# A change to a kernel

A Trainium2 kernel in raw Bass. Each change is traced through the code before it is run; then its result is given, and at the end why.

## The inputs

The reference program's inputs, by name, type and shape:

~~~text
x: float32 [8, 256, 256]
ctx_1024: float32 [8, 256, 256]
mask_BxS2_if1: int32 [8, 256]
mask_Bx1xS2_ik0: int32 [8, 1, 256]
g_xattn: float32 [4]
g_ffn: float32 [4]
L0_xattn_Wq: float32 [256, 256]
L0_xattn_Wk: float32 [256, 256]
L0_xattn_Wv: float32 [256, 256]
L0_xattn_Wcq: float32 [256, 256]
L0_xattn_Wck: float32 [256, 256]
L0_xattn_Wcv: float32 [256, 256]
L0_xattn_gamma: float32 [256]
L0_xattn_beta: float32 [256]
L0_xattn_W1: float32 [256, 256]
L0_xattn_b1: float32 [256]
L0_ffn_router_W: float32 [256, 15]
L0_ffn_router_b: float32 [15]
L0_ffn_sW1: float32 [256, 256]
L0_ffn_sb1: float32 [256]
L0_ffn_sW2: float32 [256, 256]
L0_ffn_sb2: float32 [256]
L0_ffn_eW1: float32 [15, 256, 256]
L0_ffn_eb1: float32 [15, 256]
L0_ffn_eW2: float32 [15, 256, 256]
L0_ffn_eb2: float32 [15, 256]
L1_xattn_Wq: float32 [256, 256]
L1_xattn_bq: float32 [256]
L1_xattn_Wk: float32 [256, 256]
L1_xattn_bk: float32 [256]
L1_xattn_Wv: float32 [256, 256]
L1_xattn_bv: float32 [256]
L1_xattn_Wo: float32 [256, 256]
L1_xattn_bo: float32 [256]
L1_ffn_gate_w: float32 [8, 256]
L1_ffn_expert_gate: float32 [8, 704, 256]
L1_ffn_expert_up: float32 [8, 704, 256]
L1_ffn_expert_down: float32 [8, 256, 704]
L1_ffn_shared_gate: float32 [704, 256]
L1_ffn_shared_up: float32 [704, 256]
L1_ffn_shared_down: float32 [256, 704]
L2_xattn_Wq: float32 [256, 256]
L2_xattn_bq: float32 [256]
L2_xattn_Wk: float32 [256, 256]
L2_xattn_bk: float32 [256]
L2_xattn_Wv: float32 [256, 256]
L2_xattn_bv: float32 [256]
L2_xattn_Wo: float32 [256, 256]
L2_xattn_bo: float32 [256]
L2_ffn_ln_gamma: float32 [256]
L2_ffn_ln_beta: float32 [256]
L2_ffn_Wr: float32 [8, 256]
L2_ffn_W12: float32 [8, 2048, 256]
L2_ffn_W3: float32 [8, 256, 1024]
L3_xattn_ln_gamma: float32 [256]
L3_xattn_ln_beta: float32 [256]
L3_xattn_w_q: float32 [256, 1024]
L3_xattn_w_kv: float32 [256, 2048]
L3_xattn_w_out: float32 [1024, 256]
L3_xattn_b_out: float32 [256]
L3_xattn_gate: float32 [1]
L3_ffn_shared_up: float32 [1, 256, 1024]
L3_ffn_shared_down: float32 [1, 1024, 256]
L3_ffn_routed_up: float32 [8, 256, 1024]
L3_ffn_routed_down: float32 [8, 1024, 256]
L3_ffn_router_w: float32 [256, 8]
~~~

## The kernel

This version passes the check below. Parts that the changes do not touch are left out, as marked.

~~~python
from contextlib import ExitStack
import numpy as np
import concourse.bass as bass
from concourse import mybir
from concourse.alu_op_type import AluOpType as ALU
F32 = mybir.dt.float32
F32R = mybir.dt.float32r
BF16 = mybir.dt.bfloat16
I32 = mybir.dt.int32
ACT = mybir.ActivationFunctionType
AX = mybir.AxisListType
P = 128
B = 8
S = 256
D = 256
N = B * S
T = N // P
KC = D // P
TB = S // P
BS = 128
XROWS = 64 * BS
BIG = 3.0e38
# ... lines 23 to 58 left out
        v.tensor_scalar(dst[:, t, :], src[:, t, :], st["mv"][:, t, 0:1], st["rstd"][:, t:t + 1],
                        ALU.subtract, ALU.mult)
# ... lines 61 to 65 left out
class Alloc:
# ... lines 67 to 77 left out
    def sem(self, name):
        self.sems.append(self.nc.alloc_semaphore(f"{self.name}_{name}"))
        return self.sems[-1]
def result_rows(E, K):
    return (N * K + E * (BS - 1)) // BS * BS
def moe_phase(nc, G, name, layer, E, K, FC, CG, R, NS, NRAW, EARLY, PER, glu, func, shared, w_dram, rw_dram, rb_dram=None,
# ... lines 84 to 97 left out
    UW = (2 if glu else 1) * HC
    CW = KC * UW + CG * D
# ... lines 100 to 105 left out
    NGA = 4 if LATE and glu else 8
# ... lines 107 to 114 left out
    x, ident = G["x"], G["ident"]
    tg = G["tanh_g"][:, 4 + layer:5 + layer]
    with ExitStack() as ctx:
        M = Alloc(nc, ctx, name)
        sb, ps, sem = M.sb, M.ps, M.sem
# ... lines 120 to 123 left out
        p_k, slot_r = G["p_k"], G["slot_r"]
# ... lines 125 to 135 left out
        bn, mv = (early("bn", [P, T, 6]), early("mv", [P, T, 2])) if layer == 0 else (None, G["mv"])
# ... lines 137 to 139 left out
        nT = [early(f"nT{q}", [P, KC, P]) for q in range(2)]
# ... lines 141 to 161 left out
        if LATE:
            gath = [sb(f"gath{q}", [P, K, D]) for q in range(NGA)]
        else:
            gath = [whi[:, :, :].rearrange("p r c -> p (r c)")[:, K * D * q:K * D * (q + 1)].bitcast(F32).rearrange("p (k d) -> p k d", k=K)
# ... lines 166 to 172 left out
        loaded, var_ready, rstd_ready, stats, n_ready, nt_turned, nT_ready, lg_ready = (sem(s) for s in (
# ... lines 174 to 203 left out
        def up_cols(g, k):
            at = g * CW + k * UW
            return slice(at, at + UW)
        def down_cols(g, c):
            at = g * CW + KC * UW + c * D
# ... lines 209 to 214 left out
        with nc.Block() as block:
# ... lines 216 to 250 left out
            def _(pool):
                def split_piece(u):
                    src, hi_, lo_ = pieces[u]
                    cols = raw[u % NRAW][:, 0:src.shape[1]]
# ... lines 255 to 275 left out
                if LATE:
                    at, q = loads[-1]
# ... lines 278 to 515 left out
            def _(v):
                def bc_e(a):
                    return a[:, :].rearrange("p (t o) -> p t o", o=1).broadcast_to([P, T, E])
                def moments(g):
                    if layer == 0:
                        for t in range(8 * g, 8 * g + 8):
                            v.bn_stats(bn[:, t, :], x[:, t, :])
                        v.drain()
                        for t in range(8 * g, 8 * g + 8):
                            v.bn_aggr(mv[:, t, :], bn[:, t, :])
                        v.drain()
                    r8 = slice(8 * g, 8 * g + 8)
                    v.tensor_scalar(tmp[:, r8], mv[:, r8, 1], 1e-5, None, ALU.add).then_inc(var_ready, 1)
# ... lines 529 to 836 left out
def setup_phase(nc, G, I):
    with ExitStack() as ctx:
        A = Alloc(nc, ctx, "set")
        loaded = A.sem("loaded")
        before = A.sb("before", [P, P])
# ... lines 842 to 863 left out
    G = {
        "x": A.sb("x", [P, T, D]),
        "ident": A.sb("ident", [P, P]),
        "identr": A.sb("identr", [P, P], F32R),
        "before_bf": A.sb("before_bf", [P, P], BF16),
        "ones_bf": A.sb("ones_bf", [P, P], BF16),
# ... lines 870 to 872 left out
        "p_k": [A.sb(f"p_{k}", [P, T]) for k in range(3)],
        "slot_r": A.sb("slot_r", [P, T, 3], I32),
        "tanh_g": A.sb("tanh_g", [P, 8]),
        "mv": A.sb("mv", [P, T, 2]),
# ... lines 877 to 881 left out
def moe_layer(nc, G, I, layer, jobs=(), out=None):
# ... lines 883 to 937 left out
def load_split(nc, name, jobs, st_cols, loads=None, vector_first=None, scalar_first=None, pool_work=None):
    with ExitStack() as ctx:
        A = Alloc(nc, ctx, name)
# ... lines 941 to 984 left out
def wide_phase(nc, G, I, name, layer, K, rows, weights, w, inner, gate):
# ... lines 986 to 999 left out
    with ExitStack() as ctx:
        A = Alloc(nc, ctx, name)
        sb, ps, sem = A.sb, A.ps, A.sem
        hl = lambda n, shape: [sb(f"{n}_{h}", shape, F32R) for h in ("hi", "lo")]
        x, ident = G["x"], G["ident"]
        wq, wk, wv, wo = (w[n] for n in ("q", "k", "v", "o"))
        seen = sb("seen", [P, TB])
        tg, bo, gb, gate_sb = sb("tg", [P, 1]), sb("bo", [P, D]), sb("gb", [P, 2, D]), sb("gate", [P, 1])
        bn, mv = sb("bn", [P, T, 6]), sb("mv", [P, T, 2])
        root, root2, var, minus_half = (sb(n, [P, T]) for n in ("root", "root2", "var", "minus_half"))
        gath = sb("gath", [P, TB, K, D])
        QT, KT = hl("QT", [P, H, S]), hl("KT", [P, 8, S])
        V = hl("V", [P, TB, HD])
        n_sb = sb("n", [P, TB, D])
        nT, cT = hl("nT", [P, KC, S]), hl("cT", [P, KC, S])
# ... lines 1015 to 1022 left out
        loaded, tg_ready, cleared, c_in = (sem(n) for n in ("loaded", "tg_ready", "cleared", "c_in"))
        rows_in, rows_used, mv_ready, root_ready, biased, bo_ready = (
            sem(n) for n in ("rows_in", "rows_used", "mv_ready", "root_ready", "biased", "bo_ready"))
        s_ready, m_ready, e_done, r_done, n_done, t_ready, ph_done, pl_done, pv_done, oh_done, ol_done, out_ready = (
            sem(n) for n in ("s_ready", "m_ready", "e_done", "r_done", "n_done", "t_ready", "ph_done", "pl_done", "pv_done",
                             "oh_done", "ol_done", "out_ready"))
        n_ready, rd_ready, rd_hi, rd_done = (sem(n) for n in ("n_ready", "rd_ready", "rd_hi", "rd_done"))
        CUTS = [1, B - 1]
        PIECES = [*range(K), "stats", "means"]
        TAKE = dict(zip((*range(10 - 2 * (K - 1), 12, 2), 12, 13), PIECES))
# ... lines 1033 to 1045 left out
        def bc_t(a, n):
            return a.rearrange("p (o n) -> p o n", o=1).broadcast_to([P, TB, n])
        with nc.Block() as block:
            @block.sync
            def _(sp):
                def load_c(i, lo, nxt):
                    b = i + nxt
                    srcs = [G["ctxT"][h][b] if isinstance(b, int) else
                            G["ctxT"][h][bass.ds(sp.snap(b), 1)].rearrange("o p k s -> (o p) k s") for h in range(2)]
                    if not (isinstance(i, int) and i + nxt == 0):
                        wait_own(sp, rd_ready, i, lo, nxt - 1, "V1", 1, False)
                    for h in range(2):
                        sp.dma_start(cT[h][:, :, :].bitcast(F32), srcs[h]).then_inc(c_in, 16)
# ... lines 1059 to 1160 left out
            def _(act):
# ... lines 1162 to 1180 left out
                def round_(i, lo, turn, a, pos, kind, part):
                    bank = r_ps[pos % 2]
                    both = bank[:, :].rearrange("p (c s) -> p c s", c=2)
# ... lines 1184 to 1224 left out
            def _(v):
                def take_rows(b, piece):
                    tiles = range(TB * b, TB * b + TB)
                    if piece == 0:
                        v.wait_ge(rows_in, 16 * TB * K * (b + 1))
                    v.drain()
                    if piece == "stats":
                        for t in tiles:
                            ins = v.bn_stats(bn[:, t, :], x[:, t, :])
                    elif piece == "means":
                        for t in tiles:
                            ins = v.bn_aggr(mv[:, t, :], bn[:, t, :])
                        ins.then_inc(mv_ready, 1)
                    else:
                        for t in tiles:
                            ins = v.scalar_tensor_tensor(x[:, t, :], gath[:, t % TB, piece, :], G["p_k"][piece][:, t:t + 1], x[:, t, :], ALU.mult, ALU.add)
                        if piece == K - 1:
                            ins.then_inc(rows_used, 1)
# ... lines 1243 to 1267 left out
                def moments(b):
                    tiles = range(TB * b, TB * b + TB)
                    v.drain()
                    for t in tiles:
                        v.bn_stats(bn[:, t, :], x[:, t, :])
                    v.drain()
                    for t in tiles:
                        v.bn_aggr(G["mv"][:, t, :], bn[:, t, :])
                def residual(b, t, src):
                    if t == 0:
                        v.wait_ge(biased, b + 1)
                    xt = x[:, TB * b + t, :]
                    return v.scalar_tensor_tensor(xt, src, tg[:, 0:1], xt, ALU.mult, ALU.add)
                def round_(i, lo, a, pos, kind, part):
                    bank = r_ps[pos % 2]
                    both = bank[:, :].rearrange("p (c s) -> p c s", c=2)
# ... lines 1284 to 1289 left out
                    elif kind == "nT":
                        v.tensor_tensor(nT[1][:, part, :], bank[:, 0:S], nT[0][:, part, :].bitcast(F32), ALU.subtract).then_inc(rd_done, 1)
# ... lines 1292 to 1297 left out
                    elif kind == "kT":
                        v.tensor_tensor(KT[1][:, 2 * part:2 * part + 2, :], both, KT[0][:, 2 * part:2 * part + 2, :].bitcast(F32), ALU.subtract).then_inc(rd_done, 1)
                    else:
                        half = 512 * (kind == "V1")
                        v.tensor_tensor(V[1][:, part, half:half + 512], bank[:, :], V[0][:, part, half:half + 512].bitcast(F32), ALU.subtract).then_inc(rd_done, 1)
# ... lines 1303 to 1316 left out
                v.tensor_scalar(bo[:, :], bo[:, :], tg[:, :], None, ALU.mult).then_inc(bo_ready, 1)
# ... lines 1318 to 1347 left out
            def _(pool):
                def normalize(s):
                    pool.wait_ge(r_done, s + 1)
                    pool.tensor_tensor(p_sb[s % 4][:, :, :], p_sb[s % 4][:, :, :],
                                       ri[:, s % 4, :].rearrange("p (t o) -> p t o", o=1).broadcast_to([P, TB, S]), ALU.mult).then_inc(n_done, 1)
                def fetch(b, t):
                    if b > 0 and t == 0:
                        pool.wait_ge(rows_used, b)
                    for k in range(K):
                        pool.indirect_dma_start(out=gath[:, t, k, :], out_offset=None, in_=G["rows_y"][0:rows, :],
                                                in_offset=bass.IndirectOffsetOnAxis(ap=G["slot_r"][:, TB * b + t, k:k + 1], axis=0)
                                                ).then_inc(rows_in, 16)
                def roots(b, half):
                    r2 = slice(TB * b, TB * b + TB)
                    if half == 0:
                        pool.wait_ge(mv_ready, b + 1)
# ... lines 1364 to 1378 left out
                def norm(b, piece):
                    if piece == 0 and b == 1:
                        pool.wait_ge(rd_ready, FIRST.index(("nT", 1)) + 1)
                    elif piece == 0:
                        pool.wait_ge(rd_ready, PRO + (b - 2) * NRD + [r[1:] for r in BODY].index(("nT", 1)) + 1)
                    if piece < TB:
                        at = TB * b + piece
                        pool.tensor_scalar(n_sb[:, piece, :], x[:, at, :], mv[:, at, 0:1], root2[:, at:at + 1], ALU.subtract, ALU.mult)
                        pool.drain()
                    elif piece == TB:
                        pool.tensor_tensor(n_sb[:, :, :], n_sb[:, :, :], bc_t(gb[:, 0, :], D), ALU.mult)
                        pool.drain()
                    else:
                        pool.tensor_tensor(n_sb[:, :, :], n_sb[:, :, :], bc_t(gb[:, 1, :], D), ALU.add).then_inc(n_ready, 1)
                def add_bias(b):
                    pool.tensor_tensor(x_of(b), x_of(b), bc_t(bo[:, :], D), ALU.add).then_inc(biased, 1)
# ... lines 1395 to 1399 left out
                pool.drain().then_inc(cleared, 1)
# ... lines 1401 to 1406 left out
                pool.wait_ge(bo_ready, 1)
                for s in range(LEAD - 1):
                    normalize(s)
                for i in range(B):
                    for h in range(H):
# ... lines 1412 to 1416 left out
                        if i == 0 and h in (1, 2):
                            norm(1, 2 * h - 2)
                            norm(1, 2 * h - 1)
# ... lines 1420 to 1424 left out
                        if 0 < i < B - 1 and h in (0, 1):
                            norm(i + 1, 2 * h)
                            norm(i + 1, 2 * h + 1)
                        if h == 10:
                            add_bias(i)
def small_phase(nc, G, I, name, layer, K, rows, weights, w, mask, biases, rotary):
    H, dh, L = 16, 16, 8
    NS = B * H
    scale = 0.25
    NEG = -1.0e9 if rotary else -BIG
    QB = 384 if rotary else 512
    MC = 3 if rotary else 2
# ... lines 1437 to 1460 stand in the diff
        return 2 * b + 1 + ((kind == "k") == (b > 0))
    with ExitStack() as ctx:
        A = Alloc(nc, ctx, name)
        sb, ps, sem = A.sb, A.ps, A.sem
        hl = lambda n, shape: [sb(f"{n}_{h}", shape, F32R) for h in ("hi", "lo")]
        x, ident, identr = G["x"], G["ident"], G["identr"]
        wq, wk, wv, wo = (w[n] for n in ("q", "k", "v", "o"))
# ... lines 1468 to 1474 stand in the diff
        if rotary:
            cs = sb("cs", [P, TB, 3, 8])
            tri_f, tri, ident16 = sb("tri_f", [P, P]), sb("tri", [P, 2, P], BF16), sb("ident16", [P, P], BF16)
            bad, ok16, kq = sb("bad", [P, B, TB]), sb("ok16", [P, B, TB], BF16), sb("kq", [P, B, TB])
            dg, dgc = sb("dg", [P, B, TB, P], BF16), sb("dgc", [P, B, P], BF16)
            ind = sb("ind", [P, B, P])
            r1, r2, r3, r4 = (sb(f"turn{q}", [P, TB, D]) for q in range(4))
        n_sb = sb("n", [P, TB, D])
        nT, cT = hl("nT", [P, KC, S]), hl("cT", [P, KC, S])
        qf, kf = sb("qf", [P, TB, D]), sb("kf", [P, TB, D])
        qs, ks = (sb(n, [P, TB, H, 4, dh], F32R) for n in ("qs", "ks"))
        QT = [sb(f"QT{q}", [P, 2, H // 2, S], F32R) for q in range(2)]
        KT = [sb(f"KT{q}", [P, H // 2, S], F32R) for q in range(2)]
# ... lines 1488 to 1492 left out
        ri = sb("ri", [P, 16])
        o_sb = sb("o", [P, TB, D])
        OT = hl("OT", [P, 2, S])
        s_ps = [ps(f"s{q}", [P, 512]) for q in range(2)]
        t_ps = [ps(f"t{q}", [P, 512]) for q in range(2)]
        o_ps = [ps(f"o{q}", [P, 512]) for q in range(2)]
        r_ps = [ps(f"r{q}", [P, 512]) for q in range(2)]
        loaded, masks_in, tables_in, bo_in, c_in, row_in = (sem(n) for n in ("loaded", "masks_in", "tables_in", "bo_in", "c_in", "row_in"))
# ... lines 1501 to 1511 stand in the diff
            return bank[:, :].rearrange("p (c s) -> p c s", c=2)
        def rotate(e, b, kind, a1, a2):
            f = qf if kind == "q" else kf
            half = lambda y, i: y[:, :, :].rearrange("p t (h e d) -> p t h e d", e=2, d=8)[:, :, :, i, :]
            tab = lambda q, n: cs[:, :, q, :].rearrange("p t (o d) -> p t o d", o=1).broadcast_to([P, TB, n, 8])
            e.tensor_tensor(a1[:, :, :].rearrange("p t (h d) -> p t h d", d=8), f[:, :, :].rearrange("p t (h d) -> p t h d", d=8), tab(0, 32), ALU.mult)
# ... lines 1518 to 1521 left out
            if kind == "q":
                e.drain()
                for t in range(TB):
                    ins = e.tensor_scalar(f[:, t, :], f[:, t, :], kq[:, b, t:t + 1], None, ALU.mult)
            return ins
        def done(kind, b, part=0):
            return USED[(kind, b, part)]
        with nc.Block() as block:
            @block.sync
            def _(sp):
                def load_c(b):
                    if b > 0:
                        sp.wait_ge(rd_ready, POS[("v", b - 1, 0)] + 1)
                    for h in range(2):
# ... lines 1536 to 1544 stand in the diff
                            n = 4 * b + part
                            sp.wait_ge(mt_done, n + 1)
                            for e in range(2):
                                sp.dma_start(QT[b % 2][64 * e + 49:64 * e + 50, e, 2 * part:2 * part + 2, :].bitcast(F32),
                                             mT[n % 2][4 * e:4 * e + 4, :].bitcast(F32)).then_inc(row_in, 16)
                        if kind == "v" and b < B - 1:
                            load_c(b + 1)
            @block.tensor
            def _(pe):
                def scores(s):
                    b, h = divmod(s, H)
                    j = h // 4
                    if h % 4 == 0:
                        pe.wait_ge(rd_act, done("qT", b, j))
                        pe.wait_ge(rd_dve, done("kT", b, j))
                    if s == H:
                        pe.wait_ge(cleared, 2)
                    if s >= 2:
                        pe.wait_ge(m_done, s - 1)
                    bank, q, k = s_ps[s % 2], QT[b % 2], KT[b % 2]
                    if rotary:
# ... lines 1566 to 1572 left out
                    mm.then_inc(s_ready, 1)
                def shifted(s):
# ... lines 1575 to 1577 left out
                    if s >= 2:
                        pe.wait_ge(e_done, s - 1)
                    bank, q, k = t_ps[s % 2], QT[b % 2], KT[b % 2]
                    if rotary:
                        if s == 0:
                            pe.wait_ge(dg_done, 1)
# ... lines 1584 to 1590 left out
                    mm.then_inc(st_ready, 1)
                def values(s):
                    b, h = divmod(s, H)
                    g, half = h % 8, s // 8
                    if h == 0:
                        pe.wait_ge(rd_dve, done("v", b))
                    if g == 0 and half >= 2:
                        pe.wait_ge(on_done, half - 1)
# ... lines 1599 to 1604 left out
                    pe.wait_ge(e_done, s + 1)
# ... lines 1606 to 1610 left out
                    for i, (t, c, at) in enumerate(blocks):
                        mm = pe.matmul(out[:, t, g, :], p[:, at:at + P], v[:, c, h, :], start=(not rotary and g == 0 and i == 0),
                                       stop=(i == len(blocks) - 1), skip_group_check=True)
                    mm.then_inc(pv_done, 1)
                def project(bank, src, w_, swap=False):
                    for t in range(TB):
                        at = (1 - t if swap else t) * P
                        for k in range(KC):
                            mm = mm3(pe, bank[:, t * D:(t + 1) * D], [y[:, k, at:at + P] for y in src], [y[:, k, :] for y in w_],
                                     k == 0, k == KC - 1)
                    return mm
                def round_(kind, b, part):
                    pos = POS[(kind, b, part)]
                    bank = r_ps[pos % 2]
                    if pos >= 2:
                        before = ROUNDS[pos - 2][1:]
                        pe.wait_ge(rd_act if before[0] in ON_ACT else rd_dve, USED[before])
                    if kind == "nT":
                        pe.wait_ge(n_ready, b + 1)
                        for k in range(KC):
                            for t in range(TB):
                                mm = pe.transpose(bank[:, k * S + t * P:k * S + (t + 1) * P], n_sb[:, t, k * P:(k + 1) * P], ident[:, :])
                    elif kind == "q":
                        pe.wait_ge(rd_dve, done("nT", b))
                        mm = project(bank, nT, wq)
                    elif kind == "k":
                        pe.wait_ge(c_in, 32 * (b + 1))
                        mm = project(bank, cT, wk)
                    elif kind == "v":
# ... lines 1640 to 1646 stand in the diff
                            for t in range(TB):
                                at = c * S + (1 - t if kind == "qT" else t) * P
                                mm = pe.transpose(bank[:, at:at + P].bitcast(F32R), flat[:, t, (2 * part + c) * P:(2 * part + c + 1) * P], identr[:, :])
                    elif kind == "mt":
                        n = 4 * b + part
                        pe.wait_ge(mq_ready, n + 1)
                        mm = pe.transpose(bank[0:8, 0:P], mm_sb[n % 2][:, :, :, :].rearrange("p e a t -> p (e a t)"), ident[:, :])
                    elif kind == "OT":
                        pe.wait_ge(on_done, 2 * b + part + 1)
                        for t in range(TB):
                            mm = pe.transpose(bank[:, t * P:(t + 1) * P], o_sb[:, t, part * P:(part + 1) * P], ident[:, :])
                    else:
                        pe.wait_ge(rd_dve, done("OT", b, 1))
# ... lines 1660 to 1666 stand in the diff
                        pe.matmul(cnt[:, :, 1], G["ones_bf"][:, :], ok16[:, :, 0], start=False, stop=True, skip_group_check=True).then_inc(counted, 1)
                    if s == -8:
                        pe.wait_ge(cleared, 1)
                        if rotary:
                            pe.wait_ge(tri_ready, 1)
                    if rotary and s == -3:
                        pe.wait_ge(dg_done, 1)
                        for q in range(2):
                            pe.matmul(o_ps[q][:, :], G["ones_bf"][:, :], dgc[:, 4 * q:4 * q + 4, :], start=True, stop=True).then_inc(ind_ready, 1)
# ... lines 1676 to 1684 left out
            def _(act):
                def weights_of(s):
                    act.wait_ge(st_ready, s + 1)
                    if s >= 3:
                        act.wait_ge(pv_done, s - 2)
                    act.activation(p_sb[s % 3][:, :], t_ps[s % 2][:, 0:QB], ACT.Exp).then_inc(e_done, 1)
                def lay_hi(b, kind):
                    f, dst = (qf, qs) if kind == "q" else (kf, ks)
                    act.wait_ge(q_ready if kind == "q" else k_ready, b + 1)
                    if b > 0:
                        act.wait_ge(rd_ready, POS[(kind + "T", b - 1, 3)] + 1)
                    src = f[:, :, :].rearrange("p t (h d) -> p (t h) d", d=dh)
                    flat = dst[:, :, :, :, :].rearrange("p t h g d -> p (t h) g d")
                    src = src.rearrange("p n (o d) -> p n o d", o=1).broadcast_to([P, TB * H, 2, dh])
                    act.activation(flat[:, :, 0:2, :] if kind == "q" else flat[:, :, 0:3:2, :], src, ACT.Copy).then_inc(laid_hi, 1)
                def round_(kind, b, part):
                    pos = POS[(kind, b, part)]
                    bank = r_ps[pos % 2]
                    if kind == "nT":
                        act.wait_ge(rd_ready, pos + 1)
                        act.activation(nT[0][:, :, :], both(bank), ACT.Copy).then_inc(nT_hi, 1)
                    elif kind == "qT":
                        act.wait_ge(rd_ready, pos + 1)
                        if b >= 2:
                            act.wait_ge(st_ready, 16 * (b - 2) + 4 * part + 4)
# ... lines 1710 to 1712 left out
                    elif kind == "mt":
                        n = 4 * b + part
                        act.wait_ge(rd_ready, pos + 1)
# ... lines 1716 to 1718 left out
                        act.drain().then_inc(mt_done, 1)
                        act.drain().then_inc(rd_act, 1)
                    elif kind == "OT":
                        act.wait_ge(rd_ready, pos + 1)
                        act.activation(OT[0][:, part, :], bank[:, 0:S], ACT.Copy).then_inc(OT_hi, 1)
                act.dma_start(mi[:, :], mask).then_inc(masks_in, 16)
                if rotary:
                    act.dma_start(cs[:, :, :, :], I["rotary"]).then_inc(tables_in, 16)
                    act.dma_start(tri_f[:, :], I["causal"][:, 0, 0:P]).then_inc(tables_in, 16)
                act.dma_start(bo[:, :], weights["bo"].rearrange("(a d) -> a d", a=1).broadcast_to([P, D])).then_inc(bo_in, 16)
# ... lines 1729 to 1745 left out
            def _(v):
                def largest(s):
                    b, h = divmod(s, H)
                    n, e, a = s // 4, h % 2, h % 4 // 2
                    v.wait_ge(s_ready, s + 1)
                    if h % 4 == (3 if rotary else 0) and n >= 2:
                        v.wait_ge(rd_ready, POS[("mt", (n - 2) // 4, (n - 2) % 4)] + 1)
                    m = m3 if rotary else mm_sb[n % 2]
                    v.tensor_reduce(m[:, e, a, :], s_ps[s % 2][:, 0:QB].rearrange("p (c k) -> p c k", c=MC), AX.X, ALU.max).then_inc(m_done, 1)
                    if h % 4 == 3:
                        if rotary:
# ... lines 1757 to 1759 left out
                        v.drain().then_inc(mq_ready, 1)
                def lay_lo(b, kind):
                    f, dst = (qf, qs) if kind == "q" else (kf, ks)
                    v.wait_ge(laid_hi, turn_of(b, kind))
                    src = f[:, :, :].rearrange("p t (h d) -> p (t h) d", d=dh)
                    flat = dst[:, :, :, :, :].rearrange("p t h g d -> p (t h) g d")
                    lo, hi = (2, 0) if kind == "q" else (1, 0)
                    v.tensor_tensor(flat[:, :, lo, :], src, flat[:, :, hi, :].bitcast(F32), ALU.subtract).then_inc(laid_lo, 1)
                def normalize(half):
                    b, g = divmod(half, 2)
                    v.wait_ge(pv_done, 8 * half + 8)
                    if half >= 2:
                        v.wait_ge(rd_ready, POS[("OT", b - 1, g)] + 1)
                    o = o_ps[half % 2][:, 0:16 * (dh + 1)].rearrange("p (n c) -> p n c", c=dh + 1)
                    v.reciprocal(ri[:, :], o[:, :, dh])
                    v.drain()
                    out = o_sb[:, :, g * P:(g + 1) * P].rearrange("p t (h d) -> p t h d", d=dh)
# ... lines 1777 to 1799 stand in the diff
                    for t in tiles:
                        v.bn_stats(bn[:, t, :], x[:, t, :])
                    v.drain()
                    for t in tiles:
                        v.bn_aggr(G["mv"][:, t, :], bn[:, t, :])
                def round_(kind, b, part):
                    pos = POS[(kind, b, part)]
                    bank = r_ps[pos % 2]
                    if kind == "nT":
                        v.wait_ge(nT_hi, b + 1)
                        v.tensor_tensor(nT[1][:, :, :], both(bank), nT[0][:, :, :].bitcast(F32), ALU.subtract).then_inc(rd_dve, 1)
                    elif kind in ("q", "k"):
                        v.wait_ge(rd_ready, pos + 1)
                        f, j = (qf, 0) if kind == "q" else (kf, 1)
                        if b > 0:
                            v.wait_ge(laid_hi, turn_of(b - 1, kind))
                        v.scalar_tensor_tensor(f[:, :, :], both(bank), scale if kind == "q" else 1.0, bc_t(b3[:, j, :]), ALU.mult, ALU.add)
                        v.drain().then_inc(rd_dve, 1)
                        if rotary and b == 0 and kind == "q":
                            v.wait_ge(kq_done, 1)
                            rotate(v, 0, "q", r3, r4).then_inc(q_ready, 1)
                        elif rotary:
                            v.drain().then_inc(f_raw, 1)
                        else:
                            v.drain().then_inc(q_ready if kind == "q" else k_ready, 1)
                    elif kind == "v":
                        v.wait_ge(rd_ready, pos + 1)
                        if b >= 2:
                            v.wait_ge(pv_done, 16 * (b - 1))
                        heads = lambda a: a.rearrange("p t (h d) -> p t h d", d=dh)
                        v.tensor_tensor(vp[b % 2][:, :, :, 0:dh], heads(both(bank)), heads(bc_t(b3[:, 2, :])), ALU.add).then_inc(rd_dve, 1)
                    elif kind == "kT":
                        v.wait_ge(rd_ready, pos + 1)
                        if b >= 2:
                            v.wait_ge(st_ready, 16 * (b - 2) + 4 * part + 4)
                        v.tensor_copy(KT[b % 2][:, 2 * part:2 * part + 2, :], both(bank)).then_inc(rd_dve, 1)
                    elif kind == "OT":
                        v.wait_ge(OT_hi, 2 * b + part + 1)
# ... lines 1838 to 1850 stand in the diff
                    v.tensor_scalar(flat(bad), mi[:, :], 0.0, None, ALU.is_equal)
# ... lines 1852 to 1858 stand in the diff
                    v.drain().then_inc(kq_done, 1)
# ... lines 1860 to 1866 stand in the diff
                        v.tensor_scalar(flat(kq), flat(kq), 1.0, 0.0, ALU.add, ALU.max)
# ... lines 1868 to 1888 stand in the diff
                        moments((s - 19) // 16)
            @block.gpsimd
            def _(pool):
                def norm(b):
                    if b > 0:
                        pool.wait_ge(rd_ready, POS[("nT", b - 1, 0)] + 1)
                    r2 = slice(TB * b, TB * b + TB)
                    pool.wait_ge(mv_ready, b + 1)
                    pool.tensor_scalar(var[:, r2], mv[:, r2, 1], 1e-5, None, ALU.add)
                    pool.drain()
                    pool.tensor_tensor(rstd[:, r2], var[:, r2], minus_half[:, r2], ALU.pow)
                    pool.drain()
                    for t in range(TB):
                        at = TB * b + t
                        ins = pool.tensor_scalar(n_sb[:, t, :], x[:, at, :], mv[:, at, 0:1], rstd[:, at:at + 1], ALU.subtract, ALU.mult)
                    ins.then_inc(n_ready, 1)
                def fetch(b):
                    if b > 0:
                        pool.wait_ge(rows_used, b)
                    for t in range(TB):
                        for k in range(K):
# ... lines 1910 to 1928 stand in the diff
                        pool.memset(QT[q][64 - 64 * e:128 - 64 * e, e, :, :].bitcast(F32), 0.0)
                fetch(0)
                pool.memset(minus_half[:, :], -0.5)
                for y in (qs, ks):
                    pool.memset(y[:, :, :, 3, :].bitcast(F32), 0.0)
                pool.drain()
                if not rotary:
                    pool.memset(qs[:, :, :, 3, 0].bitcast(F32), 1.0)
                pool.memset(ks[:, :, :, 3, 1].bitcast(F32), 1.0)
                for q in range(2):
                    pool.memset(vp[q][:, :, :, dh].rearrange("p c h -> p (c h)"), 1.0)
                pool.drain()
# ... lines 1941 to 1958 stand in the diff
                    if rotary:
                        turn_in(b, "q")
                        turn_in(b, "k")
# ... lines 1962 to 1971 stand in the diff
        return {"q": I["L1_Wq"], "k": I["L1_Wk"], "v": I["L1_Wv"], "o": I["L1_Wo"], "bo": I["L1_xattn_bo"]}
    if layer == 2:
        return {"q": I["L2_xattn_Wq"], "k": I["L2_xattn_Wk"], "v": I["L2_xattn_Wv"], "o": I["L2_Wo"], "bo": I["L2_xattn_bo"]}
    return {"q": I["L3_xattn_w_q"], "k": I["L3_w_k"], "v": I["L3_w_v"], "o": I["L3_xattn_w_out"], "bo": I["L3_xattn_b_out"]}
def attention_layer(nc, G, I, layer, w=None):
    if layer == 0:
# ... lines 1978 to 1986 left out
def single_phase(nc, G, I, name, weights, rows):
# ... lines 1988 to 1991 left out
    PRODUCTS = ["nT", "QT", "KT", "cT", "V", "S", "cKT", "pT", "A", "cV", "hT", "cQT", "cS", "cpT", "cA", "h2T", "F"]
    NP = len(PRODUCTS)
    at = PRODUCTS.index
    SPLIT = [p for p in PRODUCTS if p not in ("S", "A", "cS", "cA", "F")]
    NK = T // NT
    when = lambda k, name: k // 2 * NP + {"n": at("cA") + 0.5 - NP, "tail": NP + at("QT") + 0.5}.get(name, at(name) if name in PRODUCTS else 0)
    ORDER = sorted(((when(k, name), k, name) for k in range(NK) for name in ["n", "tail", *PRODUCTS]), key=lambda s: s[:2])
    ROWS = {"hT": 1, "h2T": 2}
    with ExitStack() as ctx:
        A = Alloc(nc, ctx, name)
        sb, sem = A.sb, A.sem
        hl = lambda n, shape: [sb(f"{n}_{h}", shape, F32R) for h in ("hi", "lo")]
        x, ident, tg = G["x"], G["ident"], G["tanh_g"][:, 0:1]
# ... lines 2005 to 2014 left out
        xT, QT, KT, V, pT, cT = (hl_u(n) for n in ("xT", "QT", "KT", "V", "pT", "cT"))
        c_raw, h2_sb = per("c_raw", [P, NT, D]), per("h2", [P, NT, D])
        st_n = [{n: sb(f"n_{n}{u}", shape) for n, shape in (("bn", [P, 4, 6]), ("mv", [P, 4, 2]), ("rstd", [P, 4]), ("tmp", [P, 4]), ("nb", [P, 4]))} for u in U]
        nm, rs, ri = (per(n, [P, NT]) for n in ("nm", "rs", "ri"))
        st = [{"bn": sb(f"bn{u}", [P, 4, 6]), "mv": sb(f"mv{u}", [P, 4, 2]), "rstd": sb(f"rstd{u}", [P, 4]), "tmp": sb(f"tmp{u}", [P, 4])} for u in U]
# ... lines 2020 to 2022 left out
        per_sem = lambda n: [sem(f"{n}{u}") for u in U]
        var_ready, rstd_ready, product, hi_done, used, n_stats, n_ready, rows_ready, m_ready, e_ready, c_in, c_out, gated, unit_done = (
            per_sem(n) for n in ("var_ready", "rstd_ready", "product", "hi_done", "used", "n_stats", "n_ready", "rows_ready", "m_ready", "e_ready", "c_in", "c_out", "gated", "unit_done"))
        loaded, zeroed = sem("loaded"), sem("zeroed")
# ... lines 2027 to 2034 left out
        with nc.Block() as block:
            @block.sync
            def _(sp):
                for dst, src in zip((gamma, beta, b1), rows):
                    sp.dma_start(dst[:, :], src.rearrange("(a d) -> a d", a=1).broadcast_to([P, D])).then_inc(loaded, 16)
# ... lines 2040 to 2045 left out
        def store_c(sp, k):
            sp.wait_ge(used[k % 2], k // 2 * NP + at("cT") + 1)
# ... lines 2048 to 2050 left out
        with nc.Block() as block:
            @block.sync
            def _(sp):
                for k in range(T // NT):
                    u = k % 2
                    if k >= 2:
                        sp.wait_ge(product[u], (k // 2 - 1) * NP + at("cT") + 1)
# ... lines 2058 to 2063 left out
                for r in range(0, XROWS, 512):
                    sp.dma_start(G["rows_x"][r:r + 512, :].rearrange("(p t) d -> p t d", p=P), zeros[:, :, :].broadcast_to([P, 4, D])).then_inc(zeroed, 16)
                sp.wait_ge(zeroed, 16 * len(range(0, XROWS, 512)))
            @block.tensor
            def _(pe):
# ... lines 2069 to 2092 left out
                for _, k, name in ORDER:
                    u, i = k % 2, k // 2
                    if name in PRODUCTS:
                        if name == "nT":
                            before(u, i, name, None)
                            pe.wait_ge(n_ready[u], i + 1)
# ... lines 2099 to 2161 left out
            def _(v):
# ... lines 2163 to 2172 left out
                def norm(u, dst, src):
                    s = st[u]
                    statistics(u, s, src, 1e-3)
                    for t in range(NT):
                        v.scalar_tensor_tensor(src[:, t, :], src[:, t, :], s["mv"][:, t, 0:1], gamma[:, :], ALU.subtract, ALU.mult)
                    v.drain()
                    v.wait_ge(rstd_ready[u], roots[u])
                    for t in range(NT):
                        ins = v.scalar_tensor_tensor(dst[:, t, :], src[:, t, :], s["rstd"][:, t:t + 1], beta[:, :], ALU.mult, ALU.add)
                    return ins
                for _, k, name in ORDER:
# ... lines 2184 to 2193 left out
                    else:
                        src = bank(u, i, name)
                        tiles = rows4(src[:, :, :])
# ... lines 2197 to 2252 left out
        G = globals_of(nc, Alloc(nc, ctx, "g"))
# ... lines 2254 to 2260 left out
        moe_layer(nc, G, I, 3, out=out)
# ... lines 2262 to 2266 left out
    I = {name[3:]: nc.dram_tensor(name, a.shape, mybir.dt.from_np(a.dtype), kind="ExternalInput").ap()
         for name, a in arrays.items()}
# ... lines 2269 to 2272 left out
~~~

## The check

Each version is built for the chip and then run in the instruction-level simulator with its race detector on. The run must end, and the outputs must be finite and agree with the reference within bounds. A version can fail by a data race, a semaphore race, a deadlock, NaN or inf, wrong values, a read of memory that it has not written, or a refusal by the build. The simulator fills memory that was never written with NaN and refuses most reads of bytes that still belong to an earlier tile. The race detector takes semaphore waits and drains, with what follows from them, as order. Queue order serves between TensorE's matmuls and transposes, except in the row-tile case below; on another engine it does not order a compute instruction's write after an earlier compute instruction's read, whatever the distance. It also counts as data races, when nothing orders them, two engines on one PSUM bank and 32-partition quadrant, reads included; two matmuls from different row tiles of one tiling mode into one bank and quadrant; and two Pool instructions in which different Q7 cores both read or both write the same 16 partitions, the cores being counted from each operand's start partition. A wait on an engine's compute instruction covers its earlier compute instructions. Most reads of SBUF or PSUM bytes last written under another tensor's name are refused, padding included.

## Change 1, to the kernel above

~~~diff
--- before.py
+++ after.py
@@ -1437,24 +1437,18 @@
     plan = [(-11, "nT", 0), (-10, "q", 0), (-9, "k", 0), (1, "v", 0), (2, "qT", 0), (4, "kT", 0), (8, "qT", 1), (9, "kT", 1),
             (11, "qT", 2), (12, "kT", 2), (13, "qT", 3), (14, "kT", 3), (13, "mt", 0), (17, "mt", 1), (21, "mt", 2), (25, "mt", 3),
             (26, "OT", 0), (34, "OT", 1), (35, "out", 0)]
-    own = [{("k", 0): -14, ("v", 0): -13, **{("kT", j): -12 for j in range(4)}, ("nT", 0): -10, ("q", 0): -9, ("v", 1): 1},
+    own = [{("k", 0): -12, ("v", 0): -11, ("nT", 0): -10, ("q", 0): -9, ("v", 1): 1},
            {("nT", 0): -7, ("q", 0): -6, ("k", 0): -5, ("qT", 0): 5, ("kT", 0): 6}] + [{}] * (B - 2)
     ROUNDS = sorted(((16 * (b - 1) + own[b].get((kind, part), at), kind, b, part) for b in range(B) for at, kind, part in plan),
                     key=lambda r: r[0])
     POS = {r[1:]: i for i, r in enumerate(ROUNDS)}
-    LAY = {(16 * (b - 1) + (-2 if (kind == "q") == (b > 0) else -1) + 5 * (b == 1)): (b, kind) for b in range(B) for kind in ("q", "k")
-           if (b, kind) != (0, "k")} | {-28: (0, "k")}
+    LAY = {(16 * (b - 1) + (-2 if (kind == "q") == (b > 0) else -1) + 5 * (b == 1)): (b, kind) for b in range(B) for kind in ("q", "k")}
     ON_ACT = ("qT", "mt")
     USED = {}
     for r in ROUNDS:
         USED[r[1:]] = 1 + sum((k in ON_ACT) == (r[1] in ON_ACT) for k, _, _ in USED)
     FIRST, LAST = ROUNDS[0][0], ROUNDS[-1][0] + 1
-    TAKE = {}
-    for b in range(B):
-        for q, piece in enumerate([*range(K), "stats", "means"]):
-            off = -20 if K == 2 else (-21, -20, -19, -16, -16)[q] if b == 2 else (-26, -25, -19, -16, -16)[q]
-            at = (-29, -11)[b] if b < 2 else 16 * (b - 1) + off
-            TAKE.setdefault(at, []).append((b, piece))
+    TAKE = [-27, -11, *(16 * (b - 1) - 20 for b in range(2, B))]
     def rounds_at(s):
         return [r[1:] for r in ROUNDS if r[0] == s]
     def turn_of(b, kind):
@@ -1468,7 +1462,6 @@
         bn, mv = sb("bn", [P, T, 6]), sb("mv", [P, T, 2])
         rstd, var, minus_half = (sb(n, [P, T]) for n in ("rstd", "var", "minus_half"))
         gath = sb("gath", [P, TB, K, D])
-        biased, bo_ready, km_ready = sem("biased"), sem("bo_ready"), sem("km_ready")
         tg, bo, b3 = sb("tg", [P, 1]), sb("bo", [P, D]), sb("b3", [P, 3, D])
         mi = sb("mi", [P, B * TB], I32)
         km = sb("km", [P, B * TB])
@@ -1501,11 +1494,11 @@
         rows_in, rows_used, mv_ready = (sem(n) for n in ("rows_in", "rows_used", "mv_ready"))
         masked, counted, kq_done, dg_done, ind_ready, ind_done = (
             sem(n) for n in ("masked", "counted", "kq_done", "dg_done", "ind_ready", "ind_done"))
-        n_ready, aux_q, aux_k, f_raw, q_ready, k_ready, laid_hi, laid_lo = (
-            sem(n) for n in ("n_ready", "aux_q", "aux_k", "f_raw", "q_ready", "k_ready", "laid_hi", "laid_lo"))
+        n_ready, aux_done, f_raw, q_ready, k_ready, laid_hi, laid_lo = (
+            sem(n) for n in ("n_ready", "aux_done", "f_raw", "q_ready", "k_ready", "laid_hi", "laid_lo"))
         tri_ready, cleared, rd_ready, rd_act, rd_dve, nT_hi, OT_hi = (sem(n) for n in ("tri_ready", "cleared", "rd_ready", "rd_act", "rd_dve", "nT_hi", "OT_hi"))
-        s_ready, m_done, mq_ready, mt_done, st_ready, e_done, pv_done, on_done = (
-            sem(n) for n in ("s_ready", "m_done", "mq_ready", "mt_done", "st_ready", "e_done", "pv_done", "on_done"))
+        s_ready, m_done, mq_ready, mt_done, st_ready, e_done, pv_done, on_done, x_done = (
+            sem(n) for n in ("s_ready", "m_done", "mq_ready", "mt_done", "st_ready", "e_done", "pv_done", "on_done", "x_done"))
         def bc_t(a):
             return a.rearrange("p (o n) -> p o n", o=1).broadcast_to([P, TB, D])
         def both(bank):
@@ -1536,9 +1529,9 @@
                         sp.dma_start(cT[h][:, :, :].bitcast(F32), G["ctxT"][h][b]).then_inc(c_in, 16)
                 def row(dst, src):
                     sp.dma_start(dst, src.rearrange("(a d) -> a d", a=1).broadcast_to([P, D])).then_inc(loaded, 16)
+                load_c(0)
                 for q in (1, 2, 0):
                     row(b3[:, q, :], biases[q])
-                load_c(0)
                 for s in range(FIRST, LAST):
                     for kind, b, part in rounds_at(s):
                         if kind == "mt":
@@ -1640,7 +1633,7 @@
                         mm = project(bank, cT, wv)
                     elif kind in ("qT", "kT"):
                         if part == 0:
-                            pe.wait_ge(aux_q if kind == "qT" else aux_k, b + 1)
+                            pe.wait_ge(aux_done, b + 1)
                             pe.wait_ge(laid_lo, turn_of(b, kind[0]))
                         flat = (qs if kind == "qT" else ks)[:, :, :, :, :].rearrange("p t h g d -> p t (h g d)")
                         for c in range(2):
@@ -1660,7 +1653,7 @@
                         mm = project(bank, OT, wo, swap=True)
                     mm.then_inc(rd_ready, 1)
                 for s in range(FIRST, max(LAST, NS + 2)):
-                    if rotary and s == -28:
+                    if rotary and s == -26:
                         pe.wait_ge(masked, 1)
                         cnt = t_ps[0][:, 0:B * TB].rearrange("p (b t) -> p b t", t=TB)
                         pe.matmul(cnt, G["before_bf"][:, :], ok16[:, :, :], start=True, stop=False, skip_group_check=True)
@@ -1777,23 +1770,20 @@
                     o4 = o_ps[half % 2][:, 0:16 * (dh + 1)].rearrange("p (t h c) -> p t h c", t=2, h=8)
                     r4 = ri[:, :].rearrange("p (t h o) -> p t h o", t=2, o=1).broadcast_to([P, 2, 8, dh])
                     v.tensor_tensor(out, o4[:, :, :, 0:dh], r4, ALU.mult).then_inc(on_done, 1)
-                def take_rows(b, piece):
-                    tiles = range(TB * b, TB * b + TB)
-                    if piece == 0:
-                        v.wait_ge(rows_in, 16 * TB * K * (b + 1))
-                    v.drain()
-                    if piece == "stats":
-                        for t in tiles:
-                            ins = v.bn_stats(bn[:, t, :], x[:, t, :])
-                    elif piece == "means":
-                        for t in tiles:
-                            ins = v.bn_aggr(mv[:, t, :], bn[:, t, :])
-                        ins.then_inc(mv_ready, 1)
-                    else:
-                        for t in tiles:
-                            ins = v.scalar_tensor_tensor(x[:, t, :], gath[:, t % TB, piece, :], G["p_k"][piece][:, t:t + 1], x[:, t, :], ALU.mult, ALU.add)
-                        if piece == K - 1:
-                            ins.then_inc(rows_used, 1)
+                def take_rows(b):
+                    v.wait_ge(rows_in, 16 * TB * K * (b + 1))
+                    for k in range(K):
+                        for t in range(TB):
+                            at = TB * b + t
+                            v.scalar_tensor_tensor(x[:, at, :], gath[:, t, k, :], G["p_k"][k][:, at:at + 1], x[:, at, :], ALU.mult, ALU.add)
+                        v.drain()
+                    v.drain().then_inc(rows_used, 1)
+                    for t in range(TB * b, TB * b + TB):
+                        v.bn_stats(bn[:, t, :], x[:, t, :])
+                    v.drain()
+                    for t in range(TB * b, TB * b + TB):
+                        ins = v.bn_aggr(mv[:, t, :], bn[:, t, :])
+                    ins.then_inc(mv_ready, 1)
                 def moments(b):
                     tiles = range(TB * b, TB * b + TB)
                     v.drain()
@@ -1838,13 +1828,11 @@
                         v.tensor_tensor(OT[1][:, part, :], bank[:, 0:S], OT[0][:, part, :].bitcast(F32), ALU.subtract).then_inc(rd_dve, 1)
                     elif kind == "out":
                         v.wait_ge(rd_ready, pos + 1)
-                        v.wait_ge(biased, b + 1)
                         xb = x[:, TB * b:TB * b + TB, :]
-                        v.scalar_tensor_tensor(xb, both(bank), tg[:, 0:1], xb, ALU.mult, ALU.add).then_inc(rd_dve, 1)
+                        v.scalar_tensor_tensor(xb, both(bank), tg[:, 0:1], xb, ALU.mult, ALU.add)
+                        v.drain().then_inc(rd_dve, 1)
+                        v.drain().then_inc(x_done, 1)
                 v.tensor_copy(tg[:, :], G["tanh_g"][:, layer:layer + 1])
-                for e in range(2):
-                    v.memset(QT[0][64 - 64 * e:128 - 64 * e, e, :, :].bitcast(F32), 0.0)
-                v.drain().then_inc(cleared, 1)
                 v.wait_ge(masks_in, 16)
                 if rotary:
                     flat = lambda y: y[:, :, :].rearrange("p b t -> p (b t)")
@@ -1852,7 +1840,7 @@
                     v.drain()
                     v.tensor_scalar(flat(ok16), flat(bad), -1.0, 1.0, ALU.mult, ALU.add)
                     v.drain().then_inc(masked, 1)
-                v.tensor_scalar(km[:, :], mi[:, :], 0.0, NEG, ALU.is_equal, ALU.mult).then_inc(km_ready, 1)
+                v.tensor_scalar(km[:, :], mi[:, :], 0.0, NEG, ALU.is_equal, ALU.mult)
                 v.wait_ge(loaded, 48)
                 v.tensor_scalar(b3[:, 0, :], b3[:, 0, :], scale, None, ALU.mult)
                 if not rotary:
@@ -1860,7 +1848,7 @@
                 for s in range(FIRST, max(LAST, NS + 2)):
                     if 0 <= s + L < NS:
                         largest(s + L)
-                    if rotary and s == -28:
+                    if rotary and s == -26:
                         v.wait_ge(counted, 1)
                         v.tensor_tensor(flat(kq), t_ps[0][:, 0:B * TB], flat(bad), ALU.subtract)
                         v.drain()
@@ -1868,21 +1856,15 @@
                         v.drain()
                         v.tensor_scalar(flat(kq), flat(kq), 1.0, None, ALU.min)
                         v.drain().then_inc(kq_done, 1)
-                    if s == -12:
+                    if s == 0:
                         v.wait_ge(bo_in, 16)
-                        v.tensor_scalar(bo[:, :], bo[:, :], tg[:, :], None, ALU.mult).then_inc(bo_ready, 1)
-                    if rotary and s == -10:
-                        v.tensor_tensor(dg[:, :, :, :].rearrange("p b t k -> p (b t) k"), ident[:, :].rearrange("p (o k) -> p o k", o=1).broadcast_to([P, B * TB, P]),
-                                        flat(kq).rearrange("p (n o) -> p n o", o=1).broadcast_to([P, B * TB, P]), ALU.mult)
-                        v.drain()
-                        v.tensor_tensor(dgc[:, :, :], ident[:, :].rearrange("p (o k) -> p o k", o=1).broadcast_to([P, B, P]), dg[:, :, 0, :], ALU.subtract)
-                        v.drain().then_inc(dg_done, 1)
+                        v.tensor_scalar(bo[:, :], bo[:, :], tg[:, :], None, ALU.mult)
                     if s in LAY:
                         lay_lo(*LAY[s])
                     for r in rounds_at(s):
                         round_(*r)
-                    for piece in TAKE.get(s, ()):
-                        take_rows(*piece)
+                    if s in TAKE:
+                        take_rows(TAKE.index(s))
                     if s >= 9 and (s - 9) % 8 == 0 and (s - 9) // 8 < 2 * B:
                         normalize((s - 9) // 8)
                     if s >= 19 and s % 16 == 3:
@@ -1910,19 +1892,19 @@
                             pool.indirect_dma_start(out=gath[:, t, k, :], out_offset=None, in_=G["rows_y"][0:rows, :],
                                                     in_offset=bass.IndirectOffsetOnAxis(ap=G["slot_r"][:, TB * b + t, k:k + 1], axis=0)
                                                     ).then_inc(rows_in, 16)
-                def aux(b, kind):
+                def aux(b):
                     if b > 0:
-                        pool.wait_ge(rd_ready, POS[(kind + "T", b - 1, 3)] + 1)
+                        pool.wait_ge(rd_ready, POS[("kT", b - 1, 3)] + 1)
                     for t in range(TB):
                         cols = lambda y: y[:, TB * b + t:TB * b + t + 1].broadcast_to([P, H])
-                        if kind == "k":
-                            pool.tensor_copy(ks[:, t, :, 3, 0], cols(km))
-                        elif rotary:
+                        if rotary:
                             pool.tensor_copy(qs[:, t, :, 3, 0], kq[:, b, t:t + 1].broadcast_to([P, H]))
-                    pool.drain().then_inc(aux_q if kind == "q" else aux_k, 1)
+                        pool.tensor_copy(ks[:, t, :, 3, 0], cols(km))
+                    pool.drain().then_inc(aux_done, 1)
                 def add_bias(b):
+                    pool.wait_ge(x_done, b + 1)
                     xb = x[:, TB * b:TB * b + TB, :]
-                    pool.tensor_tensor(xb, xb, bc_t(bo[:, :]), ALU.add).then_inc(biased, 1)
+                    pool.tensor_tensor(xb, xb, bc_t(bo[:, :]), ALU.add)
                 def clear(q):
                     for e in range(2):
                         pool.drain()
@@ -1941,18 +1923,24 @@
                 def turn_in(b, kind):
                     pool.wait_ge(f_raw, 2 * b + (kind == "k"))
                     rotate(pool, b, kind, r1, r2).then_inc(q_ready if kind == "q" else k_ready, 1)
-                pool.wait_ge(km_ready, 1)
-                aux(0, "k")
+                norm(0)
+                pool.wait_ge(kq_done, 1)
+                aux(0)
                 if rotary:
                     pool.wait_ge(tables_in, 32)
                     turn_in(0, "k")
-                norm(0)
-                pool.wait_ge(kq_done, 1)
-                aux(0, "q")
                 fetch(1)
+                clear(0)
+                pool.drain().then_inc(cleared, 1)
+                if rotary:
+                    for b in range(B):
+                        for t in range(TB):
+                            pool.tensor_scalar(dg[:, b, t, :], ident[:, :], kq[:, b, t:t + 1], None, ALU.mult)
+                    pool.drain()
+                    for b in range(B):
+                        pool.tensor_tensor(dgc[:, b, :], ident[:, :], dg[:, b, 0, :], ALU.subtract)
+                    pool.drain().then_inc(dg_done, 1)
                 norm(1)
-                pool.wait_ge(bo_ready, 1)
-                add_bias(0)
                 for b in range(1, B):
                     if b < B - 1:
                         fetch(b + 1)
@@ -1962,10 +1950,12 @@
                     if b == 1:
                         clear(1)
                         pool.drain().then_inc(cleared, 1)
-                    aux(b, "q")
-                    aux(b, "k")
                     if b < B - 1:
                         norm(b + 1)
+                    aux(b)
+                    if b >= 2:
+                        add_bias(b - 2)
+                for b in (B - 2, B - 1):
                     add_bias(b)
 def head_sources(I, layer):
     if layer == 1:
~~~

### Trace

**Step 1. Hunks in order.**
- `own`, `LAY`, `TAKE`: block 0's k and v rounds move from -30/-29 to -28/-27. Its kT rounds fall back to the plan. `(0,"k")` leaves -28. `TAKE` becomes a list of slots.
- `biased`, `bo_ready`, `km_ready` go. `aux_q`/`aux_k` become `aux_done`, and `x_done` is new.
- SP: `load_c(0)` precedes the row loads.
- PE: `aux_done` is waited on for qT and kT; the count matmuls move to s = -26.
- DVE: `take_rows` does a whole block. "out" drops its wait on `biased` and gains two drains. The QT[0] clear and the `dg` block leave, the km increment goes, and the bo scaling moves to s = 0.
- Pool: `aux` covers both kinds. `add_bias` waits on `x_done` and comes after "out". `clear(0)` and `dg`/`dgc` arrive, and the order of calls changes.

**Step 2. Schedule.** Slots are `16 * (b - 1) + at`. For b = 0: k -28, v -27, nT -26, q -25, qT0 -14, kT0 -12, qT1 -8, kT1 -7, qT2 -5, kT2 -4, qT3 -3, mt0 -3, kT3 -2, OT 10 and 18, out 19. `FIRST` is -28. `LAY` gives (0,k) at 16·(-1) - 2 = -18, (0,q) at -17, (1,q) at 3, (1,k) at 4. `turn_of(0,"k")` = 1 and `turn_of(0,"q")` = 2, so the counts on `laid_hi` and `laid_lo` match that order. For b = 2, q is 5 (slot 14) and k is 6 (slot 15), which also agree. `largest(s + L)` takes head 0 at s = -8, after qT0 and kT0, and head 12 at s = 4, after -3 and -2. The tables are consistent.

**Step 3. Can the Pool prologue block?** Pool runs `fetch(0)`, then `norm(0)`, which waits `mv_ready` 1. DVE gives that in `take_rows(0)` at s = -27, which needs only `rows_in` 16·2·K. Next comes `kq_done`: DVE at s = -26 waits `counted`, and PE's slot -26 needs only `masked`, raised in DVE's prologue. PE's nT at -26 needs `n_ready` 1, given before Pool waits on `kq_done`. `turn_in(0,"k")` waits `f_raw` 0 + 1 = 1, raised by the k round at -28. `fetch(1)` waits `rows_used` 1, raised at -27. Then `cleared`, `dg_done` and `norm(1)` follow; `norm(1)` needs `mv_ready` 2 from s = -11. PE wants `cleared` 1 at -8 and `dg_done` at -3. No cycle appears.

**Step 4. Are km and kq ordered before `aux(0)`?** DVE writes km before `v.drain().then_inc(kq_done, 1)` in both variants: the prologue when not rotary, s = -26 when rotary. `pool.wait_ge(kq_done, 1)` precedes `aux(0)`, so dropping `km_ready` loses nothing. For b > 0, `aux` waits for `("kT", b - 1, 3)`; qT3 sits one slot before kT3, so the old qs has also been read by PE.

**Step 5. Moved clears and `dg`.** `clear(0)` writes partitions 64–127 for e = 0 and 0–63 for e = 1, with a drain before each, so Pool's cores are kept apart. SP's mt row goes to partition 64e + 49 of index e, outside the cleared half. The ACT qT copies' destination lines are left out. The `dg` writes on Pool use ident and kq in SBUF, legal for that engine, and a drain separates `dg` from `dgc`. The t_ps[0] count read by DVE precedes `kq_done`, and PE's `shifted(0)` waits `dg_done`, which Pool raises after `kq_done`. That bank reuse is ordered.

**Step 6. `take_rows`.** For each k, two `scalar_tensor_tensor` on x are followed by `v.drain()`. `rows_used` rides a drain, so gath may be refilled. `bn_stats`, drain, `bn_aggr`, then `mv_ready` on the last. The three accesses are in drained order.

**Step 7. Pool steady loop.** At b = 2: `fetch(3)` needs `rows_used` 3 (slot -4); `turn_in(2,"q")` needs `f_raw` 4 (q at slot 6); `norm(3)` needs `mv_ready` 4 (slot 12); `aux(2)` needs kT(1,3) at slot 14; PE wants `aux_done` 3 at slot 18. `add_bias(0)` then waits `x_done` 1 from slot 19. At b = 3, `fetch(4)` follows, and `take_rows(4)` is at slot 28, later than 19. The last trip, b = 7, does `add_bias(5)`, then 6 and 7 with `x_done` 7 and 8. All waits can be met.

**Step 8. bo.** `bo` is scaled at s = 0 and read by Pool after `x_done` 1 from slot 19. `x_done` is raised by a DVE drain that comes after the scaling, so losing `bo_ready` does no harm.

**Step 9. Who reads x after "out"?** The new sequence is: DVE `v.scalar_tensor_tensor(xb, both(bank), tg[:, 0:1], xb, ...)`, a drain raising `rd_dve`, a drain raising `x_done`. Pool: `pool.wait_ge(x_done, b + 1)`, then `pool.tensor_tensor(xb, xb, bc_t(bo[:, :]), ALU.add)`, which writes x tiles 2b and 2b + 1 and increments nothing.

The DVE loop body, however, ends each slot with `if s >= 19 and s % 16 == 3:` and `moments((s - 19) // 16)`. Out(0) is at slot 19, and 19 % 16 = 3, so `moments(0)` runs in the same slot, directly after the round (with `normalize` tested between: (19 - 9) % 8 = 2, not taken). It does `v.drain()` and then `v.bn_stats(bn[:, t, :], x[:, t, :])` for t = 0, 1.

Does anything hold those reads until the bias is in, or hold the bias until they finish? On the DVE side, `moments` has only its own drains, and no semaphore is raised by `add_bias` at all. On the Pool side, the waits before `add_bias(0)` reach `x_done` 1, which DVE raised before `moments(0)` started; `aux(2)` reaches only slot 14. As the Trainium skill's architecture page says, engines run independently and synchronize only through semaphores. The Pool write and the DVE read of x tiles 0 and 1 are therefore unordered both ways. In the old code the bias came first, through `v.wait_ge(biased, b + 1)`, so x was final at "out".

The same holds for every block: b = 4 at slot 83 (83 % 16 = 3) and b = 7 at slot 131. For b = 7, Pool's `add_bias(7)` waits only `x_done` 8, also raised before `moments(7)`.

**Step 10. Consequence in values.** If DVE reads first, `G["mv"]` holds statistics of x without the bias, which would also be wrong for any later user. That is second to the unordered access, which exists on every schedule.

**Step 11. Weighing.** Steps 2 to 8 close: no cycle, no count mismatch, no unwritten operand in the printed lines. Step 9 does not close. The expected first failure is a data race on x between Pool's `add_bias` and DVE's `bn_stats` in `moments`. Wrong statistics could follow, but the detector should report the race first.

Verdict before the run: it fails with a data race (chance of passing: 3 in 100).

### Result

The version failed with a data race.

~~~text
RaceCondition: Single-core race (core 0)
READ(g_x) without proper synchronization with prior op WRITE(g_x) which is Pool instruction #238, but this READ is only synchronized with Pool instructions through #237.
Prior Instruction I-14109 :  PL TensorTensor wait:S[att1_x_done]>=1 out=[dt.float32@g_x_set:[[4096, 128], [1, 512]]] in=[dt.float32@g_x_set:[[4096, 128], [1, 512]], dt.float32@att1_bo_set:[[256, 128], [0, 2], [1, 256]]] op=AluOpType.add 
Current Instruction I-13172 : DVE BNStats out=[dt.float32@att1_bn_set:[[96, 128], [1, 6]]] in=[dt.float32@g_x_set:[[4096, 128], [1, 256]]] 
~~~

## Trying a fix

Step 9 found this: Pool's TensorTensor, #238, behind `att1_x_done` >= 1, is `add_bias`; the unsynchronized DVE BNStats reading `g_x` is in `moments`. A repair must raise a count on the bias add and make `moments(b)` wait for b + 1.

~~~diff
--- before.py
+++ after.py
@@ -1463,4 +1463,5 @@
         rstd, var, minus_half = (sb(n, [P, T]) for n in ("rstd", "var", "minus_half"))
         gath = sb("gath", [P, TB, K, D])
+        biased = sem("biased")
         tg, bo, b3 = sb("tg", [P, 1]), sb("bo", [P, D]), sb("b3", [P, 3, D])
         mi = sb("mi", [P, B * TB], I32)
@@ -1786,4 +1787,5 @@
                     ins.then_inc(mv_ready, 1)
                 def moments(b):
+                    v.wait_ge(biased, b + 1)
                     tiles = range(TB * b, TB * b + TB)
                     v.drain()
@@ -1905,5 +1907,5 @@
                     pool.wait_ge(x_done, b + 1)
                     xb = x[:, TB * b:TB * b + TB, :]
-                    pool.tensor_tensor(xb, xb, bc_t(bo[:, :]), ALU.add)
+                    pool.tensor_tensor(xb, xb, bc_t(bo[:, :]), ALU.add).then_inc(biased, 1)
                 def clear(q):
                     for e in range(2):
~~~

The wait puts each `bn_stats` after the completed bias, so both order and statistics are right. The risk is a deadlock, since DVE now waits in the slot of "out". Before `add_bias(0)` Pool needs only DVE slots up to 14, and before `add_bias(b - 2)` slots up to 16b - 18, against the wait at 16b - 13. One semaphore returns where several were removed. A second fault in left-out lines remains possible. Chance of passing: 88 in 100.

The patched version passed the check.

The run confirms the cause and the patch; the patched version was not run on a chip. The patch cures the fault and keeps the late bias, but holds DVE in the slot of "out" until Pool's add ends. In the forecast's slot count, slot 14 is a PE round, which `aux(2)` waits for. Each `add_bias(b - 2)` also waits on `x_done` from slot 16b - 13, which DVE raises just before the new wait, so that wait closes no cycle. The "must" of the try is too strong: the old order, with the bias before "out" and a wait on `biased` there, passed as well.

## Why change 1 failed

The rule that decides the case is the one that step 9 takes from the Trainium skill's architecture page: engines order each other only through semaphores. `x_done` orders DVE's update before Pool's add, not that add before a later DVE read, and the `v.drain()` in `moments` orders only DVE's own work. Before the change "out" waited on `biased`.

A chip would be harmed too: `G["mv"]` could take statistics of x with the bias missing or partly written (not run).

The trace in hindsight. The verdict before the run was right, by the true cause, and step 9 decided it. Step 5 left the ACT qT destinations open as left-out lines; the run of the patched version shows that nothing there fails the check.

To carry over. When a change moves a write of shared data to after the point where a consumer on another engine used to find it final, look for a semaphore wait, or a chain of them, from the moved write to each later reader on another engine; the signal that starts the write does not order the read after it.
